# A change to a kernel

A Trainium2 kernel in raw Bass. Each change is traced through the code before it is run; then its result is given, and at the end why.

## The inputs

From the reference program:

~~~python
kernel_name = 'mk_xattn_ffn_d1_seqx_r4_2a1544'
~~~

The reference program's inputs, by name, type and shape:

~~~text
x: float32 [16, 100, 512]
ctx_2048: float32 [16, 361, 512]
L0_xattn_Wq: float32 [512, 512]
L0_xattn_bq: float32 [512]
L0_xattn_Wkv: float32 [512, 1024]
L0_xattn_bkv: float32 [1024]
L0_xattn_Wp: float32 [512, 512]
L0_xattn_bp: float32 [512]
L0_ffn_w13: float32 [2816, 512]
L0_ffn_w2: float32 [512, 1408]
L0_ffn_norm_w: float32 [1408]
~~~

## The kernel

This version passes the check below. Parts that the changes do not touch are left out, as marked.

~~~python
from contextlib import ExitStack
import numpy as np
# ... lines 3 to 9 stand in the diff
P = 128
TOK, C, KEYS, H, HD = 1600, 512, 5776, 16, 32
FF = 1408
NK = C // P
NF = FF // P
NT = -(-TOK // P)
LAST = TOK - (NT - 1) * P
FULL = NT - 1
NU = -(-KEYS // P)
ULAST = KEYS - (NU - 1) * P
KP = NU * P
GH = 4
NG = H // GH
GC = GH * HD
PAIRT = 2 * FULL + 1
NA = H // 2 * PAIRT
PHASE = GH // 2 * PAIRT
PARTS = 3
# ... lines 28 to 33 stand in the diff
CW = [min(CHUNK, KEYS - c) for c in range(0, KEYS, CHUNK)]
NC_ = len(CW)
ODD_HEAD_AT, EVEN_HEAD_AT = [1, 3, 5, 6, 8], [13, 14, 16, 18, 20]
OUT_AT = 11
# ... lines 38 to 44 stand in the diff
DEEP = 4
W2_SPLIT = [(0, 4), (4, 8), (8, NF)]
RING = 4
MAGIC = 12582912.0
LN255 = float(np.log(255.0))
EPS = 1e-5
F16_UNIT = float(2.0 ** 24)
# ... lines 52 to 58 left out
STEP_OF_UNIT = plan_units()
# ... lines 60 to 67 left out
class Chain:
    def __init__(self, eng, sem):
        self.eng, self.sem, self.n = eng, sem, 0
    def mark(self, ins):
        self.n += 1
        ins.then_inc(self.sem, 1)
    def sync(self):
        self.eng.wait_ge(self.sem, self.n)
    def link(self, ins):
        self.mark(ins)
        self.sync()
def build(nc, x, ctxt, ctxl, Wq, bq, Wkv, bkv, Wp, bp, w13T, w2T, norm_w, eye, Qd, Kd, Vd, Od, out):
    ctx = ExitStack()
    with ctx:
        def sb(name, shape, dt):
            return ctx.enter_context(nc.sbuf_tensor(name, shape, dt))
# ... lines 84 to 107 stand in the diff
            return scope.enter_context(nc.sbuf_tensor(name, [P] + shape, dt))[:]
# ... lines 109 to 118 stand in the diff
        for r in (1, 0, 2):
            KT[r] = tmp(f"KT{r}", [KEYS], BF16)
        QT = ring("QT", 3, [NT * P], BF16)
        with ExitStack() as early:
            WQ = tmp("WQ", [NK, C], F32, early)
            XT = ring("XT", 2, [C], F32, early)
            XN = ring("XN", 2, [C], F32, early)
            XNT = ring("XNT", 2, [NK, P], F32, early)
            QF = tmp("QF", [H, HD], F32, early)
            QG = tmp("QG", [H, HD], F32, early)
            QS = ring("QS", 2, [H, P], BF16, early)
            BQ = tmp("BQ", [C], F32, early)
        S = ring("S", 2, [KP], F32)
# ... lines 132 to 138 stand in the diff
        stage.close()
        stage = ExitStack()
        ctx.enter_context(stage)
        WP = tmp("WP", [NK, C], F32, stage)
# ... lines 143 to 146 left out
        W13 = tmp("W13", [NK, WPARTS, 2 * FF], F32R, stage)
        W2 = tmp("W2", [NF, WPARTS, C], F32R, stage)
        XIF = tmp("XIF", [NK, P], F32R, stage)
# ... lines 150 to 156 stand in the diff
        Y = tmp("Y", [C], F32, stage)
        XI = ring("XI", 2, [C], BF16, stage)
        XIT = tmp("XIT", [NK, P], BF16, stage)
        TG = tmp("TG", [FF], F32, stage)
        G = tmp("G", [FF], F32, stage)
        IQ = tmp("IQ", [FF], BF16, stage)
        IQT = tmp("IQT", [NF, P], BF16, stage)
        YO = ring("YO", 2, [C], F32, stage)
# ... lines 165 to 172 stand in the diff
        M = {n: sem(n) for n in names}
        s_ct = [sem(f"s_ct{r}") for r in range(RING)]
        s_kt = [sem(f"s_kt{r}") for r in range(3)]
        s_qt = [sem(f"s_qt{r}") for r in range(3)]
        s_tr = [sem(f"s_tr{r}") for r in range(2)]
        s_vq = [sem(f"s_vq{r}") for r in range(3)]
        block = ctx.enter_context(nc.Block())
        x_v = x
        wkv_v = Wkv.rearrange("(k p) c -> p k c", p=P)
        def unit_rows(u):
            return ULAST if u == NU - 1 else P
        def unit_bank(g, u):
            if g == 0 or STEP_OF_UNIT[g, u] < 0:
                return (PO if u % 2 else PK)[:, 0:2 * GC]
            half = g * NU + u - first_of_step(g, u)
            return PK[:, half * 2 * GC:(half + 1) * 2 * GC]
# ... lines 189 to 193 left out
        def last_of_step(g, u):
            a, b = UNITS[STEP_OF_UNIT[g, u]][-1]
            return a * NU + b
        def stored_v(kb):
            return (kb - NBT) // 2 + 1
# ... lines 199 to 207 stand in the diff
                k = g * NU + u
                n = unit_rows(u)
                if k >= RING:
                    sp.wait_ge(M["s_ku"], k - RING + 1)
# ... lines 212 to 224 stand in the diff
                    sp.dma_start(Kd[g, KEYS - ULAST:KEYS], KS[0:ULAST, full]).then_inc(M["s_kl"], 16)
# ... lines 226 to 245 stand in the diff
                    sp.wait_ge(M["s_xn"], t - 1)
                if t < FULL:
# ... lines 248 to 252 left out
            def load_head(h, piece):
# ... lines 254 to 264 left out
                sp.dma_start_transpose(KT[h % 3][:, c0:c0 + w].rearrange("p (a n) -> p a n", a=1),
                                       Kd[h // GH, c0:c0 + w, h % GH, :]).then_inc(s_kt[h % 3], 16)
            load_x(0)
            load_wg(0)
            for u in range(RING):
                load_unit(0, u)
            sp.dma_start(ident[:, :], eye).then_inc(M["s_w"], 16)
# ... lines 272 to 277 stand in the diff
                if t + 3 < NT:
# ... lines 279 to 282 left out
                if t == NT - 1:
                    load_wg(1)
                    for u in UNITS[-1]:
# ... lines 286 to 295 stand in the diff
                sp.dma_start(Od[:, 2 * HD * p:2 * HD * (p + 1)].rearrange("(t p) c -> p t c", p=P),
                             AO[p % 2]).then_inc(M[f"s_ao{p % 2}"], 16)
            def load_w13(k, e):
                cols = slice(e * 2 * FF // WSP, (e + 1) * 2 * FF // WSP)
                sp.dma_start(W13F[:, k, cols], w13T[k * P:(k + 1) * P, cols]).then_inc(M[f"f_w{k % 2}"], 16)
# ... lines 301 to 306 stand in the diff
            for i in range(NA):
                p, j = divmod(i, PAIRT)
                for g, u in UNITS.get(i + 3, []):
                    if u == 0:
                        load_wg(g)
# ... lines 312 to 321 stand in the diff
                    k = i - WP_AT
                    sp.dma_start(WP[:, k, :], Wp[k * P:(k + 1) * P, :]).then_inc(M["f_c"], 16)
                if i == WP_AT:
                    sp.dma_start(BP, bp.partition_broadcast(P)).then_inc(M["f_c"], 16)
# ... lines 326 to 329 left out
                    load_head(2 * p + 1, ODD_HEAD_AT.index(j))
                if j in EVEN_HEAD_AT and p + 1 < H // 2:
                    load_head(2 * p + 2, EVEN_HEAD_AT.index(j))
# ... lines 333 to 341 stand in the diff
                    load_w13(k, e)
            sp.wait_ge(M["s_pv"], NA)
# ... lines 344 to 388 left out
        def _(pe):
            def unit(g, u, slices=range(NK)):
                k = g * NU + u
                n = unit_rows(u)
                if 0 in slices:
                    pe.wait_ge(s_ct[k % RING], 16 * (k // RING + 1))
                    if u == 0:
                        pe.wait_ge(M["s_wg"], 16 * (g + 1))
                        pe.wait_ge(M["s_wg1"], 16 * (g + 1))
# ... lines 398 to 408 stand in the diff
            def x_transpose(t):
                pe.wait_ge(M["s_xn"], t + 1)
                if t:
                    pe.wait_ge(M["s_tpe"], t)
                for c in range(NK):
                    last = pe.transpose(PS[0][:, c * P:(c + 1) * P], XN[t % 2][:, c * P:(c + 1) * P], ident[:, :])
                last.then_inc(M["s_tp"], 1)
            x_transpose(0)
            for t in range(NT):
# ... lines 418 to 420 left out
                for c in range(NK):
                    last = pe.matmul(PS[1][:, 0:C], XNT[t % 2][:, c, :], WQ[:, c, :],
# ... lines 423 to 430 left out
            def scores(i, c):
# ... lines 432 to 439 left out
                for f in range(0, CW[c], 512):
                    w = min(512, CW[c] - f)
                    for h, q0, r, p0 in segs:
                        last = pe.matmul(PS[n % 2][p0:p0 + r, f:f + w], QT[h % 3][0:PARTS * HD, q0:q0 + r],
                                         KT[h % 3][0:PARTS * HD, c * CHUNK + f:c * CHUNK + f + w],
                                         start=True, stop=True)
                last.then_inc(M["s_qk"], 1)
            def values(i, part):
                _, segs = tile_of(i)
                g = i // PHASE
                h = segs[0][0] % GH
                w = HD * len(segs)
# ... lines 452 to 460 stand in the diff
                                     VI[g % 2][:, u, h * HD:h * HD + w], start=(u == 0), stop=(u == NU - 1))
                last.then_inc(M["s_pv"] if part == NPV - 1 else M["s_pvp"], 1)
# ... lines 463 to 472 left out
            def transposes(t):
# ... lines 474 to 478 left out
                for c in range(NK):
                    last = pe.transpose(PO[:, c * P:c * P + n], OL[t % 2][0:n, c * P:(c + 1) * P], ident[0:n, 0:n])
                last.then_inc(M["f_tp"], 1)
            def expand(t, half):
# ... lines 483 to 487 left out
                for f in range(0, FF, 512):
                    w = min(512, FF - f)
                    for c in range(NK):
                        if t == 0 and half == 0 and f == 0:
                            pe.wait_ge(M["f_lo"], c + 1)
                        for a in range(WPARTS):
                            last = pe.matmul(PS[half][0:n, f:f + w], XIF[:, c, 0:n],
# ... lines 495 to 501 stand in the diff
                if s < NT:
# ... lines 503 to 508 left out
                    for c in range(NK):
                        last = pe.matmul(PK[0:n, :], OT[:, c, 0:n], WP[:, c, :], start=(c == 0), stop=(c == NK - 1))
# ... lines 511 to 515 left out
                if 0 <= s - 3:
# ... lines 517 to 524 left out
                    for k in range(NF):
                        for a in range(WPARTS):
                            last = pe.matmul(PK[0:n, :], IQF[:, k, 0:n], W2[:, k, a, :],
# ... lines 528 to 534 left out
        def _(act):
            def unit_out(g, u):
                k = g * NU + u
                n = unit_rows(u)
                kb = g * NBT + u // NB
# ... lines 540 to 556 stand in the diff
                act.activation(sd[:, t % 2, 0:1], mv[:, t % 2, 1:2], ACT.Sqrt).then_inc(M["s_act"], 1)
            def x_transposed(t):
                act.wait_ge(M["s_tp"], t + 1)
                if t >= 2:
                    act.wait_ge(M["s_q"], t - 1)
                act.activation(XNT[t % 2].rearrange("p a b -> p (a b)"), PS[0][:, 0:C], ACT.Copy).then_inc(M["s_tpe"], 1)
# ... lines 563 to 567 left out
            for t in range(NT):
                if t + 2 < NT:
                    x_sqrt(t + 2)
                if t + 1 < NT:
# ... lines 572 to 577 stand in the diff
                j = i % PAIRT
                act.wait_ge(M["s_pv"], i + 1)
# ... lines 580 to 590 left out
            for i in range(NA + LAG - 1):
                if i < NA:
                    act.wait_ge(M["s_mx"], i + 1)
# ... lines 594 to 601 stand in the diff
                    values_out(i - LAG + 1)
            def split_hi(n):
# ... lines 604 to 606 left out
                else:
                    act.wait_ge(M["f_w2"], 16)
                    lo, hi = W2_SPLIT[n - NK]
# ... lines 610 to 643 left out
        @block.vector
# ... lines 645 to 694 stand in the diff
                j = t % 2
                v.wait_ge(M[f"s_x{j}"], 16 * (t // 2 + 1) + (16 if t == FULL else 0))
                link(v.bn_stats(st[:, j, 0:6], XT[j]))
                link(v.bn_aggr(mv[:, j, :], st[:, j, 0:6]))
                v.tensor_scalar(mv[:, j, 1:2], mv[:, j, 1:2], EPS, None, ALU.add).then_inc(M["s_sd"], 1)
# ... lines 700 to 703 left out
                v.tensor_scalar(XN[j], XT[j], mv[:, j, 0:1], sd[:, j, 1:2], ALU.subtract, ALU.mult).then_inc(M["s_xn"], 1)
# ... lines 705 to 709 left out
            for t in range(NT):
# ... lines 711 to 715 left out
                v.wait_ge(M["s_q"], t + 1)
                qf = QF.rearrange("p h d -> p (h d)")
                v.tensor_tensor(qf, PS[1][:, 0:C], BQ, ALU.add).then_inc(M["s_qe"], 1)
                v.wait_ge(M["s_qe"], t + 1)
# ... lines 720 to 726 stand in the diff
                if t >= 2:
                    v.wait_ge(M[f"s_qd{j}"], 16 * (t // 2))
                v.tensor_scalar(QS[j][:, :, 0:PARTS * HD].rearrange("p h (a d) -> p h a d", a=PARTS),
                                QG.unsqueeze(2).to_broadcast([P, H, PARTS, HD]), -MAGIC, None,
                                ALU.add).then_inc(M["s_qs"], 1)
                if t == NBT - 1:
                    finish(batch(0, t))
            for m in range(2):
                sl = slice(m * LAST, (m + 1) * LAST)
# ... lines 736 to 748 stand in the diff
                v.memset(S[a][:, KEYS:KP], PAD_SCORE).then_inc(M["s_pad"], 1)
            for i in range(NA):
# ... lines 751 to 755 left out
                for c in range(NC_):
# ... lines 757 to 764 left out
                    if c == 1:
                        if i in v_step_of:
                            v_step(v_step_of[i])
                        if i % PAIRT == 4 and i > PAIRT:
                            pr = i // PAIRT - 1
# ... lines 770 to 777 stand in the diff
                if n < NK:
                    w, f = W13[:, n:n + 1], W13F[:, n:n + 1]
                else:
                    lo, hi = W2_SPLIT[n - NK]
# ... lines 782 to 857 left out
                    split_lo(NK + s)
# ... lines 859 to 938 stand in the diff
                gp.wait_ge(M["s_rz"], p + 1)
                r = RZ[:, p * PAIRT:(p + 1) * PAIRT]
                for m in range(2):
# ... lines 942 to 954 stand in the diff
                               PP[i % 2][:, t0:t1, :].bitcast(U8).rearrange("p t (q b) -> p t b q", b=2)).then_inc(M["s_un"], 1)
            def split_w13(k):
                w = W13[:, k]
                gp.wait_ge(M[f"f_w{k % 2}"], 16 * WSP * (k // 2 + 1))
                gp.tensor_scalar(w[:, 0, :], W13F[:, k, :], 1.0, 0.0, ALU.mult, ALU.add).then_inc(M["f_hi"], 1)
# ... lines 960 to 982 stand in the diff
            for _, work, args in sorted(todo, key=lambda w: w[0]):
                work(*args)
            normalise(H // 2 - 1)
            gp.wait_ge(M["f_c"], 16 * (NK + 1))
# ... lines 987 to 1017 left out
def kernel(x, ctx_2048, L0_xattn_Wq, L0_xattn_bq, L0_xattn_Wkv, L0_xattn_bkv, L0_xattn_Wp, L0_xattn_bp,
# ... lines 1019 to 1023 left out
    arrays = {
# ... lines 1025 to 1027 left out
        "Wq": f(L0_xattn_Wq), "bq": f(L0_xattn_bq), "Wkv": f(L0_xattn_Wkv), "bkv": f(L0_xattn_bkv),
        "Wp": f(L0_xattn_Wp), "bp": f(L0_xattn_bp),
# ... lines 1030 to 1041 stand in the diff
    build(nc, *args, *scratch, out)
    r = run_bass_kernel_spmd(nc, [arrays], core_ids=[0])
    return r.results[0]["out"].reshape(16, TOK // 16, C)
~~~

## The check

Each version is built for the chip and then run in the instruction-level simulator with its race detector on. The run must end, and the outputs must be finite and agree with the reference within bounds. A version can fail by a data race, a semaphore race, a deadlock, NaN or inf, wrong values, a read of memory that it has not written, or a refusal by the build. The simulator fills memory that was never written with NaN and refuses most reads of bytes that still belong to an earlier tile.

## Change 1, to the kernel above

~~~diff
--- before.py
+++ after.py
@@ -3,7 +3,7 @@
 import concourse.bass as bass
 from concourse import mybir
 F32, BF16, F16 = mybir.dt.float32, mybir.dt.bfloat16, mybir.dt.float16
-U8, U16, F32R = mybir.dt.uint8, mybir.dt.uint16, mybir.dt.float32r
+I8, U8, U16, F32R = mybir.dt.int8, mybir.dt.uint8, mybir.dt.uint16, mybir.dt.float32r
 ALU = mybir.AluOpType
 ACT = mybir.ActivationFunctionType
 X = mybir.AxisListType.X
@@ -28,6 +28,8 @@
 WPARTS = 2
 PV_PART = (0, 12, 24, 36, NU)
 NPV = len(PV_PART) - 1
+VT_LO = (0, 16, 32)
+K_CAST, K_SPLIT, K_STORE = 1, 3, 4
 LAG = 4
 PAD_SCORE = 1.0e30
 CHUNK = 1536
@@ -38,7 +40,6 @@
 NB = 4
 BATCH = [list(range(b, min(b + NB, NU))) for b in range(0, NU, NB)]
 NBT = len(BATCH)
-V_BY_DVE = NBT // 2
 WSP = 4
 WP_AT = (NG - 1) * PHASE + 4
 EARLY_W = {0: WP_AT + NK, 1: NA - PAIRT + 2}
@@ -84,24 +85,24 @@
         def sem(name):
             return ctx.enter_context(nc.semaphore(name))
         ident = sb("ident", [P, P], F32)
-        bkv_b = sb("bkv_b", [P, 2, 2, GC], F32)
+        e0 = sb("e0", [P, P], F32)
+        bk_b = sb("bk_b", [P, 2, GC], F32)
+        BV = sb("BV", [P, NG], F32)
+        SV = sb("SV", [P, NG], F32)
+        VMX = sb("VMX", [P, 2, NBT], F32)
+        VS3 = sb("VS3", [P, 2, 3], F32)
         SQN = sb("SQN", [P, NT, H], F32)
         SQP = sb("SQP", [P, H // 2], F32)
-        SVB = sb("SVB", [P, C], F32)
         ZB = sb("ZB", [P, NA], F32)
         RZ = sb("RZ", [P, NA], F32)
-        VM = sb("VM", [P, GC], F32)
-        VT = sb("VT", [P, GC], F32)
-        VA = sb("VA", [P, GC], F32)
-        VR = sb("VR", [P, GC], F32)
         MN = sb("MN", [P, 2, NC_], F32)
-        MS = sb("MS", [P, 2, NC_], F32)
-        L255 = sb("L255", [P, NC_], F32)
+        MS = sb("MS", [P, 2, 1], F32)
+        MJ = sb("MJ", [P, NC_], F32)
         st = sb("st", [P, 2, 8], F32)
         mv = sb("mv", [P, 2, 2], F32)
         sd = sb("sd", [P, 2, 2], F32)
         am = sb("am", [P, 3, H], F32)
-        kam = sb("kam", [P, 3, NB * GH], F32)
+        kam = sb("kam", [P, 2, 2, NB * GH], F32)
         sc = sb("sc", [P, DEEP, 16], F32)
         stage = ExitStack()
         def tmp(name, shape, dt, scope=stage):
@@ -109,10 +110,14 @@
         def ring(name, n, shape, dt, scope=stage):
             return [tmp(f"{name}{r}", shape, dt, scope) for r in range(n)]
         CT = ring("CT", RING, [NK, P], F32)
-        KVB = ring("KVB", 2, [2, NB, GC], F32)
+        KB = ring("KB", 2, [NB, GH, HD + 1], F32)
+        VS = ring("VS", 2, [NB * P], F32)
+        KI = tmp("KI", [NB, GC], I8)
         KD = tmp("KD", [NB, GC], F32)
+        KE = tmp("KE", [NB, GC], F32)
         KS = tmp("KS", [NB, GH, P], BF16)
-        VQ = ring("VQ", 3, [NB, GC], F32)
+        VQ = ring("VQ", 3, [NB * P], F32)
+        VB = ring("VB", 2, [NB * P], BF16)
         WG = tmp("WG", [NK, 2, GC], F32)
         VI = [tmp("VI0", [NU, GC], BF16)]
         KT = [None] * 3
@@ -132,7 +137,7 @@
         Pr = ring("Pr", 2, [NU // 2, P, 2], U8)
         PP = ring("PP", 2, [NU // 2, P], U16)
         with ExitStack() as early:
-            VF = tmp("VF", [NU, GC], F32, early)
+            VF = tmp("VF", [KP], F32, early)
         PT = ring("PT", 2, [NU, P], U16)
         VI.append(tmp("VI1", [NU, GC], BF16))
         AO = ring("AO", 2, [NT, 2 * HD], F32)
@@ -150,7 +155,7 @@
         IQF = tmp("IQF", [NF, P], F32R, stage)
         WN = tmp("WN", [FF], F32, stage)
         OL = ring("OL", 2, [C], F32, stage)
-        OL2 = SVB[:]
+        OL2 = tmp("OL2", [C], F32, stage)
         OT = tmp("OT", [NK, P], F32, stage)
         XB = tmp("XB", [C], F32, stage)
         X1 = ring("X1", DEEP, [C], F32, stage)
@@ -165,8 +170,8 @@
         PS = [ctx.enter_context(nc.psum_tensor(f"PS{i}", [P, CHUNK], F32)) for i in range(2)]
         PO = ctx.enter_context(nc.psum_tensor("PO", [P, C], F32))
         PK = ctx.enter_context(nc.psum_tensor("PK", [P, C], F32))
-        names = """cst s_x0 s_x1 s_w s_sd s_xn s_tp s_tpe s_q s_qe s_qs s_qd0 s_qd1 s_wg s_wg1 s_bk0 s_bk1 s_ku s_kve s_kb
-                   s_kr s_kq s_kd s_kl s_kp s_vd0 s_vd1 s_vmf s_var s_vr s_vi s_vi0 s_qk s_ev s_mx s_exp s_pad s_pvp s_pv s_pve s_rz
+        names = """cst s_x0 s_x1 s_w s_sd s_xn s_tp s_tpe s_q s_qe s_qs s_qd0 s_qd1 s_wg s_wg1 s_bk0 s_bk1 s_bv s_ku s_kve
+                   s_kr s_kn s_ki s_kc s_k6 s_k8 s_kh s_kd s_kl s_kp s_vd0 s_vd1 s_vr s_vt s_vg s_vi s_wp s_qk s_ev s_mx s_exp s_pad s_pvp s_pv s_pve s_rz
                    s_nrm s_un s_ao0 s_ao1 s_dve s_act s_pool
                    f_ol0 f_ol1 f_ol2 f_ola f_tp f_tpe f_pr f_x1 f_xb f_xba f_sd1 f_sd1d f_xi f_xit
                    f_up0 f_up f_rl f_g f_ss f_sd2 f_sd2d f_gw f_iq f_iqt f_dn f_yo f_out0 f_out1 f_w0 f_w1 f_w2 f_hi f_lo f_c f_wn f_fsc f_xif f_iqf""".split()
@@ -199,9 +204,12 @@
         dve_batches = {}
         for g in range(1, NG):
             for b, us in enumerate(BATCH):
-                dve_batches.setdefault(STEP_OF_UNIT[g, us[-1]] + 3, []).append((g, b))
+                dve_batches.setdefault(STEP_OF_UNIT[g, us[-1]] + 2, []).append((g, b))
         v_step_of = {STEP_OF_UNIT[g, NU - 1] + 4: g for g in range(1, NG)}
-        v_loads = {STEP_OF_UNIT[g, NU - 1] + 4 + b: (g, b) for g in range(1, NG) for b in range(NBT)}
+        v_loads = {}
+        for g in range(1, NG):
+            for b in range(NBT):
+                v_loads.setdefault(STEP_OF_UNIT[g, NU - 1] + 4 + b // 2, []).append((g, b))
         @block.sync
         def _(sp):
             def load_unit(g, u):
@@ -212,13 +220,14 @@
                 sp.dma_start(CT[k % RING][:, :, 0:n], ctxl if u == NU - 1 else ctxt[u]).then_inc(s_ct[k % RING], 16)
             def store_v(g, b):
                 kb, us = g * NBT + b, BATCH[b]
-                sp.wait_ge(M["s_kb"], kb + 1)
-                sp.dma_start(Vd[(g - 1) * NU + us[0]:(g - 1) * NU + us[-1] + 1].rearrange("u p c -> p u c"),
-                             KVB[kb % 2][:, 1, 0:len(us), :]).then_inc(M[f"s_vd{kb % 2}"], 16)
+                sp.wait_ge(M["s_kve"], g * NU + us[-1] + 1)
+                sp.dma_start(Vd[g - 1, :, us[0] * P:(us[-1] + 1) * P],
+                             VS[kb % 2][:, 0:len(us) * P]).then_inc(M[f"s_vd{kb % 2}"], 16)
             def store_k(g, b):
                 kb, us = g * NBT + b, BATCH[b]
                 full = len(us) - (us[-1] == NU - 1)
                 sp.wait_ge(M["s_kp"], kb + 1)
+                sp.wait_ge(M["s_kh"], kb + 1)
                 sp.dma_start(Kd[g, us[0] * P:(us[0] + full) * P].rearrange("(n p) h c -> p n (h c)", p=P),
                              KS[:, 0:full].rearrange("p n h c -> p n (h c)")).then_inc(M["s_kd"], 16)
                 if full < len(us):
@@ -226,20 +235,23 @@
             def load_wg(g):
                 if g:
                     sp.wait_ge(M["s_ku"], g * NU)
-                if g >= 2:
-                    sp.wait_ge(M["s_kb"], NBT * (g - 1))
-                for w in range(2):
-                    sp.dma_start(bkv_b[:, g % 2, w, :], bkv[w * C + g * GC:w * C + (g + 1) * GC]
-                                 .partition_broadcast(P)).then_inc(M[f"s_bk{g % 2}"], 16)
+                sp.dma_start(bk_b[:, g % 2, :], bkv[g * GC:(g + 1) * GC].partition_broadcast(P)).then_inc(M[f"s_bk{g % 2}"], 16)
                 sp.dma_start(WG[:, :, 0, :], wkv_v[:, :, g * GC:(g + 1) * GC]).then_inc(M["s_wg"], 16)
                 sp.dma_start(WG[:, :, 1, :], wkv_v[:, :, C + g * GC:C + (g + 1) * GC]).then_inc(M["s_wg1"], 16)
             def load_v(g, b):
                 kb, us = g * NBT + b, BATCH[b]
                 sp.wait_ge(M[f"s_vd{kb % 2}"], 16 * stored_v(kb))
                 if kb >= NBT + 3:
-                    sp.wait_ge(M["s_vi"], kb - 2 - V_BY_DVE)
-                sp.dma_start(VQ[kb % 3][:, 0:len(us), :],
-                             Vd[(g - 1) * NU + us[0]:(g - 1) * NU + us[-1] + 1].rearrange("u p c -> p u c")).then_inc(s_vq[kb % 3], 16)
+                    sp.wait_ge(M["s_vg"], kb - NBT - 2)
+                sp.dma_start(VQ[kb % 3][:, 0:len(us) * P],
+                             Vd[g - 1, :, us[0] * P:(us[-1] + 1) * P]).then_inc(s_vq[kb % 3], 16)
+            def turn_v(g, b):
+                kb, us = g * NBT + b, BATCH[b]
+                sp.wait_ge(M["s_vg"], kb - NBT + 1)
+                if b == 0:
+                    sp.wait_ge(*((M["s_pv"], PHASE * (g - 1)) if g >= 2 else (M["s_vi"], 16 * len(VT_LO))))
+                sp.dma_start_transpose(VI[g % 2][:, us[0]:us[-1] + 1, :],
+                                       VB[kb % 2][:, 0:len(us) * P]).then_inc(M["s_vi"], 16)
             def load_x(t):
                 s = M[f"s_x{t % 2}"]
                 if t >= 2:
@@ -272,6 +284,8 @@
             load_x(1)
             sp.dma_start(WQ, Wq.rearrange("(k p) c -> p k c", p=P)).then_inc(M["s_w"], 16)
             sp.dma_start(BQ, bq.partition_broadcast(P)).then_inc(M["s_w"], 16)
+            for g in range(NG):
+                sp.dma_start(BV[:, g:g + 1], bkv[C + g * GC:C + (g + 1) * GC].rearrange("(p a) -> p a", a=1)).then_inc(M["s_bv"], 16)
             load_x(2)
             nxt = RING
             for t in range(NT):
@@ -286,10 +300,12 @@
                         load_unit(*u)
                     for piece in range(1, NC_):
                         load_head(0, piece)
-                if 1 <= t <= NBT:
-                    store_k(0, t - 1)
+                if 3 <= t:
+                    store_k(0, t - 3)
                 sp.wait_ge(M["s_qs"], t + 1)
                 sp.dma_start(Qd[t * P:(t + 1) * P], QS[t % 2]).then_inc(M[f"s_qd{t % 2}"], 16)
+            for b in range(NT - 3, NBT):
+                store_k(0, b)
             load_head(0, NC_)
             def store_out(p):
                 sp.wait_ge(M["s_nrm"], p + 1)
@@ -301,6 +317,11 @@
             sp.wait_ge(M["s_qd0"], 16 * (-(-NT // 2)))
             sp.wait_ge(M["s_qd1"], 16 * (NT // 2))
             load_head(0, 0)
+            for n, lo in enumerate(VT_LO):
+                sp.wait_ge(M["s_vt"], n + 1)
+                hi = VT_LO[n + 1] if n + 1 < len(VT_LO) else NU
+                sp.dma_start_transpose(VI[0][:, lo:hi, :],
+                                       VI[1][:, lo:hi, :].rearrange("p u c -> p (u c)")).then_inc(M["s_vi"], 16)
             for s in range(3):
                 for g, u in UNITS[s]:
                     load_unit(g, u)
@@ -312,10 +333,10 @@
                     load_unit(g, u)
                 for g, b in dve_batches.get(i, []):
                     store_v(g, b)
-                for g, b in dve_batches.get(i - 2, []):
+                for g, b in dve_batches.get(i - K_STORE, []):
                     store_k(g, b)
-                if i in v_loads:
-                    load_v(*v_loads[i])
+                for g, b in v_loads.get(i, []):
+                    load_v(g, b)
                 if j == OUT_AT and p:
                     store_out(p - 1)
                 if 0 <= i - WP_AT < NK:
@@ -333,9 +354,9 @@
                 sp.wait_ge(M["s_exp"], i + 1)
                 if i >= 2:
                     sp.wait_ge(M["s_un"], NPV * (i - 1))
-                else:
-                    sp.wait_ge(*((M["s_vi"], NBT - V_BY_DVE) if i else (M["s_vi0"], V_BY_DVE)))
                 sp.dma_start_transpose(PP[i % 2], Pr[i % 2].rearrange("p t q b -> p (t q b)").bitcast(U16)).then_inc(s_tr[i % 2], 16)
+                for g, b in v_loads.get(i - 1, []):
+                    turn_v(g, b)
             sp.wait_ge(M["s_qk"], NC_ * NA)
             for k in range(len(EARLY_W), NK):
                 for e in range(WSP):
@@ -398,11 +419,21 @@
                     done = first_of_step(g, u) if g and STEP_OF_UNIT[g, u] >= 0 else k - 1
                     if done > 0:
                         pe.wait_ge(M["s_kve"], done)
+                bank = unit_bank(g, u)
                 for c in slices:
-                    last = pe.matmul(unit_bank(g, u)[0:n, 0:2 * GC], CT[k % RING][:, c, 0:n], WG[:, c, :, :],
-                                     start=(c == 0), stop=(c == NK - 1))
+                    for d in range(2 * (c % 2), 2 * (c % 2) + 2):
+                        if c < 2:
+                            pe.matmul(bank[0:n, 0:GC], CT[k % RING][:, d, 0:n], WG[:, d, 0, :], start=(d == 0), stop=False)
+                        else:
+                            last = pe.matmul(bank[:, GC:GC + n], WG[:, d, 1, :], CT[k % RING][:, d, 0:n],
+                                             start=(d == 0), stop=(d == NK - 1))
+                    if c == 1:
+                        if u == 0:
+                            pe.wait_ge(M[f"s_bk{g % 2}"], 16 * (g // 2 + 1))
+                        pe.matmul(bank[0:n, 0:GC], e0[:, 0:n], bk_b[:, g % 2, :], start=False, stop=True)
                 if NK - 1 in slices:
                     last.then_inc(M["s_ku"], 1)
+            pe.wait_ge(M["cst"], 1)
             for u in BATCH[0]:
                 unit(0, u)
             pe.wait_ge(M["s_w"], 16 * 3)
@@ -452,9 +483,7 @@
                 pe.wait_ge(M["s_un"], NPV * i + part + 1)
                 if part == 0:
                     if i % PHASE == 0:
-                        pe.wait_ge(M["s_vi"], NBT * (g + 1) - V_BY_DVE)
-                        if g == 0:
-                            pe.wait_ge(M["s_vi0"], V_BY_DVE)
+                        pe.wait_ge(M["s_vi"], 16 * (len(VT_LO) + NBT * g))
                     pe.wait_ge(*((M["s_pve"], i) if i else (M["s_kve"], NU + NB)))
                 for u in range(*PV_PART[part:part + 2]):
                     last = pe.matmul(PO[:, 0:w], PT[i % 2][:, u, :].bitcast(F16),
@@ -495,7 +524,7 @@
                                              W13[:, c, a, half * FF + f:half * FF + f + w],
                                              start=(c == 0 and a == 0), stop=(c == NK - 1 and a == WPARTS - 1))
                 last.then_inc(M["f_up" if half else "f_up0"], 1)
-            pe.wait_ge(M["f_c"], 16 * (NK + 1))
+            pe.wait_ge(M["s_wp"], NK)
             pe.wait_ge(M["s_ev"], NC_ * NA)
             transposes(0)
             for s in range(NT + 3):
@@ -540,17 +569,35 @@
                 act.wait_ge(M["s_ku"], last_of_step(g, u) + 1 if g and STEP_OF_UNIT[g, u] >= 0 else k + 1)
                 if u % NB == 0:
                     if kb >= 2:
-                        act.wait_ge(M["s_kq"], kb - 1)
+                        act.wait_ge(M["s_kr"], kb - 1)
                     if kb >= NBT + 2:
                         act.wait_ge(M[f"s_vd{kb % 2}"], 16 * stored_v(kb - 2))
-                if u == NU - 1:
-                    act.wait_ge(M["s_vmf"], 2 * g + 1)
-                if g == 0:
-                    act.activation(KVB[kb % 2][0:n, 0, u % NB, :], unit_bank(g, u)[0:n, 0:GC], ACT.Copy)
-                    act.activation(VF[0:n, u, :], unit_bank(g, u)[0:n, GC:2 * GC], ACT.Copy).then_inc(M["s_kve"], 1)
-                    return
-                act.activation(KVB[kb % 2][0:n, :, u % NB, :], unit_bank(g, u)[0:n, 0:2 * GC].rearrange("p (a c) -> p a c", a=2),
-                               ACT.Copy).then_inc(M["s_kve"], 1)
+                if k == 0:
+                    act.wait_ge(M["s_bv"], 16 * NG)
+                bank = unit_bank(g, u)
+                act.activation(KB[kb % 2][0:n, u % NB, :, 0:HD], bank[0:n, 0:GC].rearrange("p (h d) -> p h d", d=HD), ACT.Copy)
+                v_to = VS[kb % 2][:, u % NB * P:u % NB * P + n] if g else VF[:, u * P:u * P + n]
+                act.activation(v_to, bank[:, GC:GC + n], ACT.Identity, bias=BV[:, g:g + 1]).then_inc(M["s_kve"], 1)
+            def k_round(g, b):
+                kb, n = g * NBT + b, len(BATCH[b])
+                act.wait_ge(M["s_kn"], kb + 1)
+                act.activation(KI[:, 0:n, :].rearrange("p n (h d) -> p n h d", d=HD), KB[kb % 2][:, 0:n, :, 0:HD],
+                               ACT.Copy, scale=127.0).then_inc(M["s_ki"], 1)
+                act.wait_ge(M["s_ki"], kb + 1)
+                if kb:
+                    act.wait_ge(M["s_kp"], kb)
+                act.activation(KE[:, 0:n, :], KI[:, 0:n, :], ACT.Copy).then_inc(M["s_kc"], 1)
+            def k_high(g, b):
+                kb, n = g * NBT + b, len(BATCH[b])
+                if kb:
+                    act.wait_ge(M["s_kd"], 16 * kb)
+                if b == 0 and g:
+                    act.wait_ge(M["s_kl"], 16 * g)
+                for a, (full, done) in enumerate(((KD, "s_k6"), (KE, "s_k8"))):
+                    act.wait_ge(M[done], kb + 1)
+                    top = full[:, 0:n, :].bitcast(BF16).rearrange("p n (h d w) -> p n h d w", d=HD, w=2)[:, :, :, :, 1]
+                    last = act.activation(KS[:, 0:n, :, a * HD:(a + 1) * HD], top, ACT.Copy)
+                last.then_inc(M["s_kh"], 1)
             act.wait_ge(M["cst"], 1)
             def x_sqrt(t):
                 act.wait_ge(M["s_sd"], t + 1)
@@ -572,6 +619,10 @@
                     x_transposed(t + 1)
                 for u in (BATCH[t + 1] if t + 1 < NBT else []):
                     unit_out(0, u)
+                if t < NBT:
+                    k_round(0, t)
+                if 1 <= t <= NBT:
+                    k_high(0, t - 1)
             act.wait_ge(M["s_pad"], 2)
             def values_out(i):
                 p, segs = tile_of(i)
@@ -594,8 +645,12 @@
                     if i >= 2:
                         act.wait_ge(s_tr[i % 2], 16 * (i // 2))
                     act.activation(Pr[i % 2].rearrange("p t q b -> p t b q"),
-                                   S[i % 2].rearrange("p (t b q) -> p t b q", b=2, q=P), ACT.Exp, bias=MS[:, i % 2, NC_ - 1:NC_],
+                                   S[i % 2].rearrange("p (t b q) -> p t b q", b=2, q=P), ACT.Exp, bias=MS[:, i % 2, 0:1],
                                    scale=-1.0, accum_out=ZB[:, i:i + 1]).then_inc(M["s_exp"], 1)
+                for g, b in dve_batches.get(i - K_CAST, []):
+                    k_round(g, b)
+                for g, b in dve_batches.get(i - K_SPLIT, []):
+                    k_high(g, b)
                 for u in UNITS.get(i + 1, []):
                     unit_out(*u)
                 if i >= LAG - 1:
@@ -645,50 +700,41 @@
         def _(v):
             chain = Chain(v, M["s_dve"])
             link = chain.link
-            v.memset(L255[:, 0:NC_ - 1], 0.0)
-            v.memset(L255[:, NC_ - 1:NC_], LN255)
+            link(v.memset(e0[:, :], 0.0))
+            v.memset(e0[0:1, :], 1.0)
             for a in range(2):
                 link(v.memset(AO[a], 0.0))
                 link(v.memset(QS[a], 0.0))
-                link(v.memset(KVB[a], 0.0))
-            link(v.memset(VF[:, NU - 1, :], 0.0))
+                link(v.memset(KB[a], 127.0e-8))
+                link(v.memset(VS[a], 0.0))
+            link(v.memset(VF[:, (NU - 1) * P:KP], 0.0))
             v.memset(KS, 0.0).then_inc(M["cst"], 1)
             v.wait_ge(M["cst"], 1)
             def batch(g, b):
                 kb = g * NBT + b
-                n = len(BATCH[b])
                 us = BATCH[b]
-                B_ = KVB[kb % 2]
-                vals = VF[:, us[0]:us[-1] + 1, :] if g == 0 else B_[:, 1, 0:n, :]
-                v.wait_ge(M["s_kb"], kb + 1)
-                if b == 0 and g:
-                    v.wait_ge(M["s_var"], g)
-                chain.mark(v.tensor_reduce((VM if b == 0 else VT)[:, :], vals.rearrange("p n c -> p c n"), X, ALU.max,
-                                           apply_absolute_value=True))
-                if kb >= 1:
-                    v.wait_ge(M["s_kq"], kb)
-                chain.mark(v.tensor_reduce(kam[:, 0, 0:n * GH], B_[:, 0, 0:n, :].rearrange("p n (h d) -> p n h d", d=HD),
+                n = len(us)
+                w = (n - 1) * P + unit_rows(us[-1])
+                K_ = kam[:, kb % 2]
+                v.wait_ge(M["s_kve"], g * NU + us[-1] + 1)
+                if kb >= 2:
+                    v.wait_ge(M["s_k6"], kb - 1)
+                chain.mark(v.tensor_reduce(K_[:, 0, 0:n * GH], KB[kb % 2][:, 0:n].rearrange("p n h d -> p (n h) d"),
                                            X, ALU.max, apply_absolute_value=True))
                 yield
-                chain.sync()
-                if b:
-                    ins = v.tensor_tensor(VM[:, :], VM[:, :], VT[:, :], ALU.max)
-                    ins.then_inc(M["s_vmf"], 1) if b == NBT - 1 else chain.mark(ins)
-                chain.mark(v.tensor_scalar(kam[:, 1, 0:n * GH], kam[:, 0, 0:n * GH], 1.0 / 127.0, 1e-8, ALU.mult, ALU.max))
+                vals = VS[kb % 2][:, 0:w] if g else VF[:, us[0] * P:us[0] * P + w]
+                chain.mark(v.tensor_reduce(VMX[:, g % 2, b:b + 1], vals, X, ALU.max, apply_absolute_value=True))
                 yield
                 chain.sync()
-                if b == NBT - 1:
-                    v.wait_ge(M["s_vmf"], 2 * g + 2)
-                v.reciprocal(kam[:, 2, 0:n * GH], kam[:, 1, 0:n * GH]).then_inc(M["s_kr"], 1)
+                v.reciprocal(K_[:, 1, 0:n * GH], K_[:, 0, 0:n * GH]).then_inc(M["s_kr"], 1)
                 yield
                 v.wait_ge(M["s_kr"], kb + 1)
             def v_step(g):
-                v.wait_ge(M["s_var"], g + 1)
-                link(v.tensor_scalar(VT[:, :], VA[:, :], 1.0 / 127.0, 1e-8, ALU.mult, ALU.max))
-                v.tensor_scalar(SVB[:, g * GC:(g + 1) * GC], VT[:, :], F16_UNIT, None, ALU.mult)
-                if g:
-                    v.wait_ge(M["s_vi"], NBT * g - V_BY_DVE)
-                v.reciprocal(VR[:, :], VT[:, :]).then_inc(M["s_vr"], 1)
+                T = VS3[:, g % 2]
+                link(v.tensor_reduce(T[:, 0:1], VMX[:, g % 2, :], X, ALU.max))
+                link(v.tensor_scalar(T[:, 1:2], T[:, 0:1], 1.0 / 127.0, 1e-8, ALU.mult, ALU.max))
+                link(v.tensor_scalar(SV[:, g:g + 1], T[:, 1:2], F16_UNIT, None, ALU.mult))
+                v.reciprocal(T[:, 2:3], T[:, 1:2]).then_inc(M["s_vr"], 1)
                 v.wait_ge(M["s_vr"], g + 1)
             v.wait_ge(M["s_w"], 16 * 3)
             def layernorm(t):
@@ -720,7 +766,7 @@
                 link(v.tensor_scalar(qf, qf, float(1.0 / np.sqrt(np.float32(HD))), None, ALU.mult))
                 link(v.tensor_reduce(am[:, 0, :], QF, X, ALU.max, apply_absolute_value=True))
                 link(v.tensor_scalar(am[:, 1, :], am[:, 0, :], 1.0 / 127.0, 1e-8, ALU.mult, ALU.max))
-                v.tensor_scalar(SQN[:, t, :], am[:, 1, :], -1.0, None, ALU.mult)
+                v.tensor_scalar(SQN[:, t, :], am[:, 1, :], -1.0 / 127.0, None, ALU.mult)
                 link(v.reciprocal(am[:, 2, :], am[:, 1, :]))
                 link(v.tensor_tensor(QG, QF, am[:, 2, :].unsqueeze(2).to_broadcast([P, H, HD]), ALU.mult))
                 link(v.tensor_scalar(QG, QG, MAGIC, None, ALU.add))
@@ -736,13 +782,11 @@
                 last = v.tensor_copy(SQP[sl, :], SQN[sl, FULL, :].rearrange("p (a b) -> p a b", b=2)[:, :, m])
                 link(last)
             v_step(0)
-            for b in range(V_BY_DVE):
-                us = BATCH[b]
-                q = VF[:, us[0]:us[-1] + 1, :]
-                link(v.tensor_tensor(q, q, VR[:, :].unsqueeze(1).to_broadcast([P, len(us), GC]), ALU.mult))
-                link(v.tensor_scalar(q, q, MAGIC, None, ALU.add))
-                v.tensor_scalar(VI[0][:, us[0]:us[-1] + 1, :], q, -MAGIC, None, ALU.add).then_inc(M["s_vi0"], 1)
-            v.wait_ge(M["s_vi0"], V_BY_DVE)
+            for n, lo in enumerate(VT_LO):
+                hi = VT_LO[n + 1] if n + 1 < len(VT_LO) else NU
+                q = VF[:, lo * P:hi * P]
+                link(v.tensor_scalar(q, q, VS3[:, 0, 2:3], MAGIC, ALU.mult, ALU.add))
+                v.tensor_scalar(VI[1][:, lo:hi, :].rearrange("p u c -> p (u c)"), q, -MAGIC, None, ALU.add).then_inc(M["s_vt"], 1)
             v.wait_ge(M["s_qd0"], 16 * (-(-NT // 2)))
             v.wait_ge(M["s_qd1"], 16 * (NT // 2))
             for a in range(2):
@@ -770,8 +814,8 @@
                             v.reciprocal(RZ[:, pr * PAIRT:(pr + 1) * PAIRT],
                                          ZB[:, pr * PAIRT:(pr + 1) * PAIRT]).then_inc(M["s_rz"], 1)
                 v.wait_ge(M["s_ev"], NC_ * (i + 1))
-                v.tensor_tensor_scan(MS[:, i % 2, :], MN[:, i % 2, :], L255[:, :], 3.0e38, ALU.min,
-                                     ALU.add).then_inc(M["s_mx"], 1)
+                v.tensor_scalar(MJ[:, :], MN[:, i % 2, :], LN255, None, ALU.add, ALU.min,
+                                accum_out=MS[:, i % 2, 0:1]).then_inc(M["s_mx"], 1)
             v.wait_ge(M["s_exp"], NA)
             v.reciprocal(RZ[:, NA - PAIRT:NA], ZB[:, NA - PAIRT:NA]).then_inc(M["s_rz"], 1)
             def split_lo(n):
@@ -859,80 +903,48 @@
         @block.gpsimd
         def _(gp):
             link = Chain(gp, M["s_pool"]).link
-            absmax = bass.bass_isa.ReduceOp.absmax
-            def bias(g, b):
-                kb = g * NBT + b
-                n = len(BATCH[b])
-                us = BATCH[b]
-                B_ = KVB[kb % 2]
-                if us[-1] == NU - 1:
-                    gp.wait_ge(M["s_kr"], kb - 1)
-                    if g:
-                        gp.wait_ge(M[f"s_vd{kb % 2}"], 16 * stored_v(kb - 2))
-                    gp.memset(B_[:, :, len(us) - 1, :], 0.0).then_inc(M["s_vmf"], 1)
-                    gp.wait_ge(M["s_vmf"], 2 * g + 1)
-                gp.wait_ge(M["s_kve"], g * NU + us[-1] + 1)
-                if b == 0:
-                    gp.wait_ge(M[f"s_bk{g % 2}"], 32 * (g // 2 + 1))
-                parts = [(slice(0, P), 0, n)]
-                if us[-1] == NU - 1:
-                    parts = [(slice(0, P), 0, n - 1), (slice(0, ULAST), n - 1, n)]
-                for m, (r, lo, hi) in enumerate(parts):
-                    rr = r.stop
-                    for w in range(2):
-                        kv = VF[r, us[0] + lo:us[0] + hi, :] if w and g == 0 else B_[r, w, lo:hi, :]
-                        ins = gp.tensor_tensor(kv, kv,
-                                               bkv_b[r, g % 2, w, :].unsqueeze(1)
-                                               .to_broadcast([rr, hi - lo, GC]), ALU.add)
-                        if m == len(parts) - 1 and w == 1:
-                            ins.then_inc(M["s_kb"], 1)
-                        else:
-                            link(ins)
-                gp.wait_ge(M["s_kb"], kb + 1)
+            def k_scale(g, b):
+                kb, n = g * NBT + b, len(BATCH[b])
+                m = n * GH
+                gp.wait_ge(M["s_kr"], kb + 1)
+                KA = KB[kb % 2][:, 0:n].rearrange("p n h d -> p (n h) d")[:, :, 0:HD]
+                gp.tensor_tensor(KA, KA, kam[:, kb % 2, 1, 0:m].unsqueeze(2).to_broadcast([P, m, HD]),
+                                 ALU.mult).then_inc(M["s_kn"], 1)
             def k_parts(g, b):
-                kb = g * NBT + b
-                n = len(BATCH[b])
-                B_ = KVB[kb % 2]
-                gp.wait_ge(M["s_kr"], kb + 1)
+                kb, n = g * NBT + b, len(BATCH[b])
                 m = n * GH
                 v3 = lambda a: a[:, 0:n, :].rearrange("p n (h d) -> p (n h) d", d=HD)
-                v2 = lambda a: a[:, 0:n, :].rearrange("p n c -> p (n c)")
-                part = lambda a: KS[:, 0:n, :, a * HD:(a + 1) * HD].rearrange("p n h d -> p (n h) d")
-                KA = B_[:, 0]
-                link(gp.tensor_tensor(v3(KA), v3(KA), kam[:, 2, 0:m].unsqueeze(2).to_broadcast([P, m, HD]), ALU.mult))
-                link(gp.tensor_scalar(v2(KA), v2(KA), 1.0, MAGIC, ALU.mult, ALU.add))
-                link(gp.tensor_scalar(v2(KA), v2(KA), 1.0, -MAGIC, ALU.mult, ALU.add))
-                gp.tensor_tensor(v3(KD), v3(KA), kam[:, 1, 0:m].unsqueeze(2).to_broadcast([P, m, HD]),
-                                 ALU.mult).then_inc(M["s_kq"], 1)
-                gp.wait_ge(M["s_kq"], kb + 1)
+                top = lambda a: a[:, 0:n, :].bitcast(BF16).rearrange("p n (h d w) -> p (n h) d w", d=HD, w=2)[:, :, :, 1]
+                gp.wait_ge(M["s_kc"], kb + 1)
+                if kb:
+                    gp.wait_ge(M["s_kh"], kb)
+                gp.tensor_tensor(v3(KD), v3(KE), kam[:, kb % 2, 0, 0:m].unsqueeze(2).to_broadcast([P, m, HD]),
+                                 ALU.mult).then_inc(M["s_k6"], 1)
+                gp.wait_ge(M["s_k6"], kb + 1)
+                gp.tensor_tensor(v3(KE), v3(KD), top(KD), ALU.subtract).then_inc(M["s_k8"], 1)
+                gp.wait_ge(M["s_k8"], kb + 1)
                 if kb:
                     gp.wait_ge(M["s_kd"], 16 * kb)
                 if b == 0 and g:
                     gp.wait_ge(M["s_kl"], 16 * g)
-                link(gp.tensor_scalar(part(0), v3(KD), 1.0, 0.0, ALU.mult, ALU.add))
-                link(gp.tensor_tensor(v3(KD), v3(KD), part(0), ALU.subtract))
-                link(gp.tensor_scalar(part(1), v3(KD), 1.0, 0.0, ALU.mult, ALU.add))
-                gp.tensor_tensor(part(2), v3(KD), part(1), ALU.subtract).then_inc(M["s_kp"], 1)
-                gp.wait_ge(M["s_kp"], kb + 1)
-            def v_max(g):
-                gp.wait_ge(M["s_vmf"], 2 * g + 2)
-                gp.partition_all_reduce(VA[:, :], VM[:, :], P, absmax).then_inc(M["s_var"], 1)
+                gp.tensor_tensor(KS[:, 0:n, :, 2 * HD:3 * HD].rearrange("p n h d -> p (n h) d"), v3(KE), top(KE),
+                                 ALU.subtract).then_inc(M["s_kp"], 1)
             def v_quant(g, b):
+                k = g * NBT + b
                 us = BATCH[b]
-                k = g * NBT + b
-                n = len(us)
-                q = VQ[k % 3][:, 0:n, :] if g else VF[:, us[0]:us[-1] + 1, :]
-                if b == 0 or g == 0:
+                w = (len(us) - 1) * P + unit_rows(us[-1])
+                q = VQ[k % 3][:, 0:w]
+                if b == 0:
                     gp.wait_ge(M["s_vr"], g + 1)
-                    if g >= 2:
-                        gp.wait_ge(M["s_pv"], PHASE * (g - 1))
-                if g:
-                    gp.wait_ge(s_vq[k % 3], 16 * ((k - NBT) // 3 + 1))
-                link(gp.tensor_tensor(q, q, VR[:, :].unsqueeze(1).to_broadcast([P, n, GC]), ALU.mult))
-                link(gp.tensor_scalar(q, q, 1.0, MAGIC, ALU.mult, ALU.add))
-                gp.tensor_scalar(VI[g % 2][:, us[0]:us[-1] + 1, :], q, 1.0, -MAGIC, ALU.mult,
-                                 ALU.add).then_inc(M["s_vi"], 1)
-                gp.wait_ge(M["s_vi"], k + 1 - V_BY_DVE)
+                gp.wait_ge(s_vq[k % 3], 16 * ((k - NBT) // 3 + 1))
+                link(gp.tensor_scalar(q, q, VS3[:, g % 2, 2:3], MAGIC, ALU.mult, ALU.add))
+                if k >= NBT + 2:
+                    gp.wait_ge(M["s_vi"], 16 * (len(VT_LO) + k - NBT - 1))
+                gp.tensor_scalar(VB[k % 2][:, 0:w], q, 1.0, -MAGIC, ALU.mult, ALU.add).then_inc(M["s_vg"], 1)
+            def scale_wp(k):
+                gp.wait_ge(M["f_c"], 16 * (NK + 1))
+                gp.wait_ge(M["s_vr"], NG)
+                gp.tensor_scalar(WP[:, k, :], WP[:, k, :], SV[:, k:k + 1], 1.0, ALU.mult, ALU.mult).then_inc(M["s_wp"], 1)
             def normalise(p):
                 a = AO[p % 2]
                 gp.wait_ge(M["s_pve"], PAIRT * (p + 1))
@@ -942,13 +954,14 @@
                     w = a[:, 0:FULL, m * HD:(m + 1) * HD]
                     link(gp.tensor_tensor(w, w, r[:, m * FULL:(m + 1) * FULL].unsqueeze(2).to_broadcast([P, FULL, HD]), ALU.mult))
                 w = a[:, FULL, :]
-                link(gp.tensor_tensor(w, w, r[:, 2 * FULL:2 * FULL + 1].to_broadcast([P, 2 * HD]), ALU.mult))
-                gp.tensor_tensor(a, a, SVB[:, 2 * HD * p:2 * HD * (p + 1)].unsqueeze(1).to_broadcast([P, NT, 2 * HD]),
+                gp.tensor_tensor(w, w, r[:, 2 * FULL:2 * FULL + 1].to_broadcast([P, 2 * HD]),
                                  ALU.mult).then_inc(M["s_nrm"], 1)
             def unpack(i, part):
                 t0, t1 = PV_PART[part] // 2, PV_PART[part + 1] // 2
                 if part == 0:
                     gp.wait_ge(s_tr[i % 2], 16 * (i // 2 + 1))
+                if i == 0 and part == 0:
+                    gp.wait_ge(M["s_vt"], len(VT_LO))
                 if i >= 2:
                     gp.wait_ge(*((M["s_pv"], i - 1) if part == NPV - 1 else (M["s_pvp"], (NPV - 1) * (i - 2) + part + 1)))
                 gp.tensor_copy(PT[i % 2][:, 2 * t0:2 * t1, :].rearrange("p (t b) q -> p t b q", b=2),
@@ -960,23 +973,21 @@
                 gp.wait_ge(M["f_hi"], k + 1)
                 gp.tensor_tensor(w[:, 1, :], W13F[:, k, :], w[:, 0, :].bitcast(F32), ALU.subtract).then_inc(M["f_lo"], 1)
             gp.wait_ge(M["cst"], 1)
-            gp.wait_ge(M["s_w"], 16 * 3)
-            bias(0, 0)
-            for b in range(NBT):
-                if b + 1 < NBT:
-                    bias(0, b + 1)
-                elif b == NBT - 1:
-                    v_max(0)
-                k_parts(0, b)
-            for b in range(V_BY_DVE, NBT):
-                v_quant(0, b)
+            for b in range(NBT + 1):
+                if b < NBT:
+                    k_scale(0, b)
+                if b:
+                    k_parts(0, b - 1)
+            for a in range(2):
+                link(gp.memset(VB[a], 0.0))
             todo = []
             for g in range(1, NG):
                 end = STEP_OF_UNIT[g, NU - 1]
                 for b, us in enumerate(BATCH):
-                    todo += [(STEP_OF_UNIT[g, us[-1]] + 1, bias, (g, b)), (STEP_OF_UNIT[g, us[-1]] + 3.5, k_parts, (g, b)),
-                             (end + 5 + b, v_quant, (g, b))]
-                todo.append((end + 3, v_max, (g,)))
+                    step = STEP_OF_UNIT[g, us[-1]] + 2
+                    todo += [(step + 1, k_scale, (g, b)), (step + 3, k_parts, (g, b)),
+                             (end + 4.8 + b // 2, v_quant, (g, b))]
+            todo += [(WP_AT + 6 + k, scale_wp, (k,)) for k in range(NK)]
             todo += [(i + 2.3 + 0.2 * part, unpack, (i, part)) for i in range(NA) for part in range(NPV)]
             todo += [(PAIRT * (p + 1) + LAG + 1, normalise, (p,)) for p in range(H // 2 - 1)]
             todo += [(step + WSP + 1, split_w13, (k,)) for k, step in EARLY_W.items()]
@@ -1030,12 +1041,12 @@
         "w13T": f(f(L0_ffn_w13).T), "w2T": f(f(L0_ffn_w2).T), "norm_w": f(L0_ffn_norm_w),
         "eye": np.eye(P, dtype=np.float32),
     }
-    nc = bacc.Bacc("TRN2", target_bir_lowering=False, num_devices=1)
+    nc = bacc.Bacc("TRN2", target_bir_lowering=False, num_devices=1, dynamic_dma_scratch_size=2048)
     args = [nc.dram_tensor(n, arrays[n].shape, F32, kind="ExternalInput").ap() for n in _INS]
     scratch = [
         nc.dram_tensor("q_rows", (NT * P, H, P), BF16, kind="Internal").ap(),
         nc.dram_tensor("k_rows", (NG, KEYS, GH, P), BF16, kind="Internal").ap(),
-        nc.dram_tensor("v_rows", ((NG - 1) * NU, P, GC), F32, kind="Internal").ap(),
+        nc.dram_tensor("v_rows", (NG - 1, P, KP), F32, kind="Internal").ap(),
         nc.dram_tensor("attn_out", (NT * P, C), F32, kind="Internal").ap(),
     ]
     out = nc.dram_tensor("out", (TOK, C), F32, kind="ExternalOutput").ap()
~~~

### Trace

1. The hunks in order.
 - Constants: `I8`, `VT_LO`, `K_CAST, K_SPLIT, K_STORE = 1, 3, 4`; `V_BY_DVE` goes.
 - SBUF: `e0`, `bk_b`, `BV`, `SV`, `VMX`, `VS3`, `MJ` come and `bkv_b`, `SVB`, `VM`, `VT`, `VA`, `VR`, `L255` go. `KVB` becomes `KB` and `VS`. `KI`, `KE`, `VB` are new; `VF` is channel-major; `OL2` is its own tile.
 - Semaphores: `s_kn s_ki s_kc s_k6 s_k8 s_kh s_vt s_vg s_wp s_bv` come; `s_kb s_kq s_vmf s_var s_vi0` go.
 - SP: V stored transposed, `turn_v`, `store_k(0, t - 3)`, three startup transposes into `VI[0]`.
 - PE: K group plus bias matmul, then V group, in one bank; new value waits.
 - ACT: `unit_out` split, `k_round`, `k_high`.
 - DVE: key maxima, V scale, `VI[1]` as staging, min by `accum_out`.
 - GpSimd: `k_scale`, `k_parts`, `v_quant`, `scale_wp`.
 - Build: DMA scratch of 2048, `v_rows` as `(NG - 1, P, KP)`.

2. Space. Per partition, `KB` is 2·4·4·33·4 = 4224, `VS` 4096, `KI` 512, `KE` 2048 and `VB` 2048 bytes, against 8192 for `KVB`: +4736. `VF` stays 46·128·4 = 23552 and `VQ` stays 6144. Among the persistent tiles, `SVB` and the four 512-byte V tiles go (-4096), `bkv_b` to `bk_b` is -1024 and `e0` is +512. Net growth is small and the scratch request is reduced. No space fault follows.

3. PSUM groups. For c = 0 and 1, d runs 0,1 then 2,3 on `bank[0:n, 0:GC]`, with `start=(d == 0)`, closed by the `e0` matmul with `stop=True`. For c = 2 and 3 the same d values run on `bank[:, GC:GC + n]`. Does the V start damage K? The Trainium skill's PSUM page says `first_mm` clears written-bits, not data, and the K group is already complete. The bias matmul sums row 0 of `e0` times `bk_b` row 0, so it adds the bias exactly once. Closed.

4. `e0` and `BV`. PE has `pe.wait_ge(M["cst"], 1)` before unit 0, and `e0[0:1, :]` is written ahead of the KS memset that increments `cst`. `BV` gets four DMAs, 64 in total, and ACT waits for `16 * NG` = 64 at k = 0. `s_bk0` gets 16 for g=0 and 32 by g=2, and the wait is `16 * (g // 2 + 1)`. These match.

5. Key arithmetic. `KB` carries one column of 127e-8 per head, so the maximum has the old floor times 127. `k_scale` multiplies by its reciprocal, `k_round` applies `scale=127.0` into `KI`, then copies to `KE`. `KD = KE * max`, a factor 127 too large; `SQN` now carries `-1.0 / 127.0`. The product is restored. The split is top(KD), then top of `KE = KD - top(KD)`, then the remainder. This is sound provided `KE` still holds that residual when it is read.

6. How long does `KE` hold it? There is one `KE`, with no ring index. Its writers are ACT, `act.activation(KE[:, 0:n, :], KI[:, 0:n, :], ACT.Copy)`, and GpSimd, `gp.tensor_tensor(v3(KE), v3(KD), top(KD), ALU.subtract)`. Its readers are GpSimd (the first product and part 2) and ACT in `k_high`, for a = 1: `(KE, "s_k8")`.

7. First trips on ACT. At t = 0, `k_round(0, 0)` writes KE for batch 0 and `s_kc` becomes 1. GpSimd runs `k_scale(0)`, `k_scale(1)`, `k_parts(0)`: `s_k6` = 1, `s_k8` = 1, then part 2 and `s_kp` = 1. No `s_kh` or `s_kd` wait applies at kb = 0.
 At t = 1 the printed order is `k_round(0, t)` and only then `k_high(0, t - 1)`. `k_round(0, 1)` waits `s_kn >= 2`, rounds to `KI`, waits `s_ki >= 2`, waits `s_kp >= 1`, and writes `KE` with batch 1's integers. `k_high(0, 0)` then waits `s_k6 >= 1` and copies top(KD), waits `s_k8 >= 1`, and copies top(KE).
 So the read meant for batch 0's residual comes after the overwrite in program order.

8. Is anything protecting that? The guard before the overwrite is `act.wait_ge(M["s_kp"], kb)`, which covers GpSimd's reads but not ACT's own later read. The `s_kh` wait in `k_parts` protects `KD` and GpSimd's later write of `KE`, not this ACT write. `s_k8 >= 1` was met before `s_kp >= 1`, so it says nothing of the new write.

9. Ordering of the ACT write and the ACT read. The KE copy increments `s_kc` to 2. ACT never waits on `s_kc`; only GpSimd does. Between the write and the read stand the KD copy and waits for 1 on `s_k6` and `s_k8`, already met. `k_parts(0, 1)` cannot lend an order, since its increments to 2 are not awaited. The Trainium skill's VectorE page measures a ScalarE accumulator output read stale by the next op with no semaphore, and says the vendor's compiler treats a same-engine read-after-write as needing one. The kernel itself places `act.wait_ge(M["s_ki"], kb + 1)` between its two `k_round` copies. The KE pair is an unordered write and read of the same bytes.

10. Middle and last trips. At t = 2, `k_round(0, 2)` waits `s_kp >= 2`. `k_parts(1)` needs `s_kh >= 1` (ACT, t = 1) and `s_kd >= 16`, which `store_k(0, 0)` supplies at SP t = 3. SP reaches t = 3 after `s_qs >= 3`; `x_transposed(2)` was already issued at ACT t = 1. The printed lines show no cycle, so the run gets past batch 0. `k_round(t)` again precedes `k_high(t - 1)`, through t = 11. At t = 12 only `k_high(0, 11)` runs, so the last batch alone escapes. If the pair happened to finish in order, part 1 of the other batches would hold the next batch's integers, and the scores would be wrong as well.

11. Later groups. `k_round` runs at D+1 and `k_high` at D+3, so the same overlap arises if the next batch has D' ≤ D+2. Reuse of `KB` before its `k_round` also depends on spacing. `plan_units` is left out, so neither is claimed.

12. V path. `PT` takes 2·11776 = 23552 bytes, the size of the closed `VF`, so it may reuse that place. The first `unpack` waits `s_vt >= 3`, after the last VF read. `VI[0]` needs 48 counts, and PE waits `16 * (3 + NBT * g)` = 48 at g = 0. `turn_v` for b = 0, g = 1 also waits 48 before overwriting `VI[1]`. VB reuse at k = 14 waits 16·(3+1) = 64, the first turn. `scale_wp` gives four increments and PE waits `NK`. These hold.

13. Ranking. The KE hazard is met at batch 0, on every schedule, because the order is fixed in ACT's program. It is first an unordered write and read of `KE` and, behind that, wrong key parts. With the race detector on, the run should stop at the race before any comparison. The forecast is a data race on `KE`, with wrong values as the alternative should the detector accept ACT's queue order.

Verdict before the run: it fails with a data race (chance of passing: 6 in 100).

### Result

The version failed with a data race.

~~~text
RaceCondition: Single-core race (core 0)
READ(KE) without proper synchronization with prior op WRITE(KE) which is Activation instruction #35, but this READ is only synchronized with Activation instructions through #34.
Prior Instruction I-19120 : ACT Activation wait:S[s_kp]>=1 out=[dt.float32@KE_set:[[512, 128], [1, 512]]] in=[dt.int8@KI_set:[[512, 128], [1, 512]], 0, 1, 0] func=ActivationFunctionType.Copy  update:S[s_kc]++1
Current Instruction I-19124 : ACT Activation wait:S[s_k8]>=1 out=[dt.bfloat16@KS_set+32:[[2048, 128], [128, 16], [1, 32]]] in=[dt.bfloat16@KE_set+1:[[1024, 128], [2, 512]], 0, 1, 0] func=ActivationFunctionType.Copy  update:S[s_kh]++1
~~~

## Trying a fix

Steps 7 to 9 found it: I-19120 is batch 1's `KE` copy, Activation #35; I-19124 is batch 0's `k_high` read, whose `s_k8` count of 1 orders it only through #34. `k_high` must go first; the main loop has the same order (step 11).

~~~diff
--- before.py
+++ after.py
@@ -620,8 +620,8 @@
                 for u in (BATCH[t + 1] if t + 1 < NBT else []):
                     unit_out(0, u)
+                if 1 <= t <= NBT:
+                    k_high(0, t - 1)
                 if t < NBT:
                     k_round(0, t)
-                if 1 <= t <= NBT:
-                    k_high(0, t - 1)
             act.wait_ge(M["s_pad"], 2)
             def values_out(i):
@@ -648,8 +648,8 @@
                                    S[i % 2].rearrange("p (t b q) -> p t b q", b=2, q=P), ACT.Exp, bias=MS[:, i % 2, 0:1],
                                    scale=-1.0, accum_out=ZB[:, i:i + 1]).then_inc(M["s_exp"], 1)
+                for g, b in dve_batches.get(i - K_SPLIT, []):
+                    k_high(g, b)
                 for g, b in dve_batches.get(i - K_CAST, []):
                     k_round(g, b)
-                for g, b in dve_batches.get(i - K_SPLIT, []):
-                    k_high(g, b)
                 for u in UNITS.get(i + 1, []):
                     unit_out(*u)
~~~

The residual is read before the next batch can overwrite `KE`, and the `s_ki` wait between the two keeps them ordered. No new cycle appears: the `s_kp` wait in `k_round` already needed the `s_k6`, `s_k8` and `s_kd` counts that `k_high` awaits. The remaining risk lies in the left-out schedule, where batches less than two steps apart could still reuse `KE` or `KB` too early. A pass is likely. Chance of passing: 82 in 100.

The patched version deadlocked.

~~~text
DeadlockException: Deadlock detected!
simulate(): machine quiescent with 36 timeline(s) still parked — deadlock:
  core 0 I-19893: parked on SemWait { wait: SyncWait { sync_type: semaphore, id: 118, ant_name: Some("s_ku"), wait_mode: sem_ge_imm, wait_value: Some(97), wait_reg: None }, receive_overhead_ns: 4 }
  core 0 I-22515: parked on SemWait { wait: SyncWait { sync_type: semaphore, id: 137, ant_name: Some("s_qk"), wait_mode: sem_ge_imm, wait_value: Some(177), wait_reg: None }, receive_overhead_ns: 7 }
  core 0 I-22517: parked on DeviceAcquire { device: Engine { engine: DVE, component: WAIT_STAGE }, role: OTHER, parts: DeviceParts { mask: 65535, mode: 0 } }
  core 0 I-25702: parked on SemWait { wait: SyncWait { sync_type: semaphore, id: 135, ant_name: Some("s_vi"), wait_mode: sem_ge_imm, wait_value: Some(64), wait_reg: None }, receive_overhead_ns: 35 }
[cut]
~~~

### A second try, on top of the first

The race on `KE` is gone; a deadlock that it hid now shows. The printed part names `s_ku` 97, `s_qk` 177 and `s_vi` 64; the rest is cut. `s_vi` 64 is 16·(3 + 14 - 12 - 1), GpSimd's `v_quant(1, 2)` waiting for `turn_v(1, 0)`. With `end` as in `todo`, SP issues that turn in trip end+5, behind its wait for `NPV * (i - 1)` on `s_un`, so behind `unpack(end + 3, 3)`, keyed end+5.9. The `v_quant` key is end+5.8, so it blocks that unpack: a cycle set by `end + 4.8 + b // 2`. The other two waits likely starve behind it. The key must follow the unpack. Beside it, `turn_v(1, 1)` can add to `s_vi` before the count of 64 is met, so each turn must first await the earlier turns' full count.

~~~diff
--- before.py
+++ after.py
@@ -249,6 +249,7 @@
                 kb, us = g * NBT + b, BATCH[b]
                 sp.wait_ge(M["s_vg"], kb - NBT + 1)
-                if b == 0:
-                    sp.wait_ge(*((M["s_pv"], PHASE * (g - 1)) if g >= 2 else (M["s_vi"], 16 * len(VT_LO))))
+                if b == 0 and g >= 2:
+                    sp.wait_ge(M["s_pv"], PHASE * (g - 1))
+                sp.wait_ge(M["s_vi"], 16 * (len(VT_LO) + kb - NBT))
                 sp.dma_start_transpose(VI[g % 2][:, us[0]:us[-1] + 1, :],
                                        VB[kb % 2][:, 0:len(us) * P]).then_inc(M["s_vi"], 16)
@@ -987,5 +988,5 @@
                     step = STEP_OF_UNIT[g, us[-1]] + 2
                     todo += [(step + 1, k_scale, (g, b)), (step + 3, k_parts, (g, b)),
-                             (end + 4.8 + b // 2, v_quant, (g, b))]
+                             (end + 4.95 + b // 2, v_quant, (g, b))]
             todo += [(WP_AT + 6 + k, scale_wp, (k,)) for k in range(NK)]
             todo += [(i + 2.3 + 0.2 * part, unpack, (i, part)) for i in range(NA) for part in range(NPV)]
~~~

At end+5.95 the quantisation follows all four parts of `unpack(end + 3, ...)`, so SP's `s_un` wait can be met and the turn issued. Each turn then waits only for turns already issued, which adds no cycle and orders the `s_vi` increments; the first turn still waits for 48. The final totals stay the same. What remains is a tight left-out plan, or another fault late in the run that both stops hid. Chance of passing: 72 in 100.

The patched version passed the check.

The run confirms that the race and the deadlock are gone; the patched version was not run on a chip. The patch cures both. One sentence of the first try is wrong: the `s_k8` count of 1 does not order the read through #34. It reaches batch 0's `KE` copy, through `s_kc`, but neither of batch 1's copies. Activation #34 is batch 1's copy into `KI`, just before #35, and ACT's own wait for `s_ki` at 2 covers it. The main-loop swap and the added `s_vi` wait were not tested alone. Turns no longer overlap one another, and `v_quant` stands behind one more `unpack` part. With `K_SPLIT` still 3, batches fewer than two steps apart would still misorder `KE`; whether any are depends on the left-out plan.

## Why change 1 failed

The rule comes from the first message: a read needs a wait that covers the prior write, and even on one engine such as ScalarE it needs a wait or an explicit drain. Before the change GpSimd alone made the three key parts, in one program with a wait after each step, so no other engine read or wrote the intermediate tile `KD`.

The second rule is for waits: work that waits on a transfer must not stand, in its engine's queue, ahead of work that the issuer of that transfer awaits first.

A chip would likely be harmed too (not run): ScalarE's queue is strict FIFO and the overwrite stands first, so batch 0's second part would come from batch 1's integers. A wait added between the two would order them but keep the wrong values.

The trace in hindsight. The forecast was right. Step 7 decided it by finding the call order, and step 9 by showing that ACT waits on nothing the new write raises.

Step 12 is false in "These hold". It checked the count of 64 for `VB` reuse, but not whether SP can issue that turn: the second run shows a deadlock there. The count is weak too: the turns of b = 0 and b = 1 both increment `s_vi` and can both be in flight, since the second needs only `s_vg` at 2. Partial increments of both can make 64 before the first turn has finished reading, which the Trainium skill's DMA page warns of; no run shows it.

Step 11 gave only a condition, since `plan_units` is left out. The first result settles startup only, and the pass of the patched version does not test the main-loop order alone.

To carry over. When a change splits work on a single-buffered tile over two engines and pipelines it by batch, check in each engine's program that the last read of batch b stands before the write of batch b + 1, and that a wait covers the write each read depends on. For each new wait, also check that the engine which must satisfy it is not itself waiting for work queued behind that wait.
